# A change to a kernel

A Trainium2 kernel in raw Bass. Each change is traced through the code before it is run; then its result is given, and at the end why.

## The inputs

From the reference program:

~~~python
kernel_name = 'mk_vit_tower_cls_d1_tok_img512_d41d87'
~~~

The reference program's inputs, by name, type and shape:

~~~text
x: float32 [16, 32, 32, 29]
cls_tok: float32 [1, 1, 512]
L0_tok_W: float32 [29, 512]
L0_attn_log_lambda: float32 [128]
L0_attn_B: float32 [128, 512]
L0_attn_C: float32 [512, 128]
L0_attn_log_dt: float32 []
L0_ffn_Wa: float32 [3, 160, 160]
L0_ffn_ba: float32 [3, 160]
L0_ffn_Ws: float32 [3, 160, 160]
L0_ffn_bs: float32 [3, 160]
~~~

## The kernel

This version passes the check below. Parts that the changes do not touch are left out, as marked.

~~~python
import math
from contextlib import ExitStack
import numpy as np
import concourse.bass as bass
from concourse import mybir
F32 = mybir.dt.float32
F32R = mybir.dt.float32r
ALU = mybir.AluOpType
ACT = mybir.ActivationFunctionType
AX = mybir.AxisListType
def position_table(seq_len, d_model):
    position = np.arange(seq_len, dtype=np.float32)[:, None]
    div_term = np.exp(np.arange(0, d_model, 2, dtype=np.float32) * (-math.log(10000.0) / d_model))
    pe = np.zeros((seq_len, d_model), dtype=np.float32)
    pe[:, 0::2] = np.sin(position * div_term)
    pe[:, 1::2] = np.cos(position * div_term)
    return pe
def after(eng, sem, count):
    if isinstance(count, int) and count <= 0:
        return
    eng.wait_ge(sem, count)
SU_CENTRED, SU_BW, SU_CLSVE, SU_CLSN, SU_PARTS, SU_PE, SU_VAR, SU_CLST, SU_CLSU, SU_H, SU_ALL = (
    6, 7, 10, 15, 19, 27, 28, 29, 30, 31, 32)
TS_W, TS_C, TS_R, TS_PE, TS_CLST, TS_CLSU, TS_FFN, TS_CLSH = 1, 2, 3, 3, 12, 13, 14, 15
SA_ROOT, SA_C, SA_EXP, SA_REM, SA_FFN = 3, 4, 14, 15, 17
IDENT, CONSTS = 4, 21
def vit_layer(nc, x, cls_tok, tok_w, log_lambda, B, C, log_dt, Wa, ba, Ws, bs, pe, out):
    P = 128
    BATCH, GRID_H, GRID_W, F = x.shape
    D = tok_w.shape[1]
    NS = B.shape[0]
    TOK = GRID_H * GRID_W
    TPG = 4
    GT = TPG * P
    TILES = TOK // P
    GROUPS = BATCH * TOK // GT
    DC = D // P
    BLK = 32
    NB = P // BLK
    RG = NS + BLK
    GE = Wa.shape[1]
    REM = GE - P
    EPS = 1e-5
    HALF = 0.5
    NIB_A, OPC_ADD, ALU_LO, OP_START = 0, 25, 16, 10
    IN_OP = OP_START + OPC_ADD
    X_OP = 80 + OPC_ADD
    FIELDS, NIB = 4, 16
    YC = X_OP + 2
    RESULT = 100
    OUT_LO, CARRY = 128, 160
    LO_ROW = 8
    NFEAT = 9
    KF = 2 * 2 * NFEAT
    MAGIC = 1.5 * 2.0 ** 23
    assert D == 512 and NS == P and F <= BLK - 1 and TILES == 2 * TPG and REM == 32
    xf = x.rearrange("b h w f -> (b h w) f")
    pipes = ((Wa, ba), (Ws, bs))
    ctx = ExitStack()
    with ctx:
        def sb(name, shape, dt=F32):
            return ctx.enter_context(nc.sbuf_tensor(name, shape, dt))
        def sem(name):
            return ctx.enter_context(nc.semaphore(name))
# ... lines 65 to 74 left out
        CT = sb("CT", [P, D])
        w_feat = sb("w_feat", [KF, 8, P], F32R)
        w2_main = sb("w2_main", [P, 2, P])
        w2_main_rem = sb("w2_main_rem", [P, 2, REM])
        w2_rem_main = sb("w2_rem_main", [P, 2, P])
        w2_rem = sb("w2_rem", [P, P])
        w3 = sb("w3", [P, 3, REM])
        b3 = sb("b3", [3 * REM, 1])
        b3_lo = sb("b3_lo", [3 * REM, 1])
        lo_row = sb("lo_row", [3 * REM, 1])
        pick3 = sb("pick3", [3 * REM, 6], F32R)
        nib_w = sb("nib_w", [P, FIELDS, NIB])
        hot = sb("hot", [P, NIB])
        ones4 = sb("ones4", [P, TPG])
        pick_hi = sb("pick_hi", [3 * REM, 6])
        pick_lo = sb("pick_lo", [3 * REM, 6])
        carry_cls = sb("carry_cls", [P, 1])
        B_sb = sb("B_sb", [P, D])
# ... lines 93 to 98 left out
        BW = sb("BW", [P, DC, RG])
# ... lines 100 to 110 left out
        top1 = sb("top1", [P, 2, GE])
        bot1 = sb("bot1", [REM, 2, GE])
        diag1 = sb("diag1", [P, P])
        spread1 = sb("spread1", [P, 2, P])
# ... lines 115 to 122 left out
        cls_mv = sb("cls_mv", [P, 2])
        cls_ve = sb("cls_ve", [P, 1])
        cls_sd = sb("cls_sd", [P, 1])
        cls_r = sb("cls_r", [P, 4])
# ... lines 127 to 134 left out
        ve1 = sb("ve1", [P, TPG])
        sd1 = sb("sd1", [P, TPG])
        rs1 = sb("rs1", [P, 4, TPG])
        state_raw = sb("state_raw", [P, TPG, NS])
# ... lines 139 to 154 left out
        both = sb("both", [P, TPG, 2])
# ... lines 156 to 161 left out
        hid2 = sb("hid2", [P, 3, GT])
        y3_hi = sb("y3_hi", [3 * REM, GT], F32R)
        y3T = sb("y3T", [3 * REM, GT], F32R)
        y3m = sb("y3m", [P, TPG, 6])
        res = sb("res", [P, TPG, 3])
# ... lines 167 to 174 left out
        bank = [ctx.enter_context(nc.psum_tensor(f"bank{n}", [P, 512], F32)) for n in range(8)]
# ... lines 176 to 184 left out
        const_step = sem("const_step")
        su_v = sem("su_v")
        su_a = sem("su_a")
        su_tp = sem("su_tp")
        su_t = sem("su_t")
        clip_step = sem("clip_step")
        decay_ready = sem("decay_ready")
# ... lines 192 to 210 left out
        y3_parts, y3_rounded, y3_split, y3_ready = (sem(n) for n in ("y3_parts", "y3_rounded", "y3_split", "y3_ready"))
        l3_step = sem("l3_step")
        p3 = [sem(f"p3_{n}") for n in range(8)]
        o_scaled, o_done = sem("o_scaled"), sem("o_done")
        o_stored = [sem("o_stored0"), sem("o_stored1")]
        block = ctx.enter_context(nc.Block())
        def load_x(eng, g, row, par):
            after(eng, x_split, g - 2)
            after(eng, v1[1], g - 2)
            eng.dma_start(x_in[:, par, :, :], xf[bass.ds(row, GT), :].rearrange("(c p) f -> p c f", p=P)
                          ).then_inc(x_loaded[par], 16)
        def store(eng, g, b, half, par):
            after(eng, o_done, g + 1)
            eng.dma_start(out[b, 1 + half * GT:1 + (half + 1) * GT, :].rearrange("(c p) d -> p c d", p=P),
                          o_sb[:, par, :, :]).then_inc(o_stored[par], 16)
        @block.sync
        def _(sp):
# ... lines 228 to 244 left out
            for q in range(2):
                for m, (w, bb) in enumerate(pipes):
                    r = slice(REM * (2 * q + m), REM * (2 * q + m + 1))
                    sp.dma_start(diag1[r, r], w[1, P:GE, P:GE]).then_inc(ld_f1, 16)
                    sp.dma_start(rem0[r, :], w[0, P:GE, :]).then_inc(ld_f0, 16)
                    sp.dma_start(bias_rem[r, :].unsqueeze(2), bb[0:2, P:GE].rearrange("l (p o) -> p l o", o=1),
                                 allow_slow_non_contiguous=True).then_inc(ld_f0, 16)
            for m, (w, bb) in enumerate(pipes):
                for o, row, q in ((0, RESULT, 0), (1, RESULT, 1), (2, RESULT + 1, 1)):
                    col = 2 * o + m
                    r = slice(REM * (2 * q + m), REM * (2 * q + m + 1))
                    sp.dma_start(w3[:, q, col:col + 1], w[2, row, 0:P].unsqueeze(1),
                                 allow_slow_non_contiguous=True).then_inc(ld_f3, 16)
# ... lines 258 to 280 left out
        def _(pool):
# ... lines 282 to 305 left out
            for k in range(3):
                pool.wait_ge(const_step, CONSTS - 6 + 2 * k)
                for pick, base in ((pick_hi, REM * k), (pick_lo, REM * k + LO_ROW)):
                    g.affine_select(out=pick[:, :], in_=pick[:, :], compare_op=ALU.not_equal, fill=1.0, base=-base,
                                    pattern=[[-1, 6]], channel_multiplier=1).then_inc(const_step, 1)
            pool.wait_ge(const_step, CONSTS)
            def split_x(n, par):
                after(pool, x_loaded[par], 16 * n["load"])
                after(pool, xT_ready, n["g"] - 2)
                parts, xin = x_parts[:, par, :, :, :], x_in[:, par, :, :]
                g.tensor_tensor(parts[:, :, 0, 0:F], xin, ones4[:, :].unsqueeze(2).to_broadcast([P, TPG, F]), ALU.mult).then_inc(x_hi, 1)
                g.tensor_copy(parts[:, :, 2, 0:F], xin).then_inc(x_hi, 1)
                after(pool, x_hi, 2 * n["g"])
                g.tensor_tensor(parts[:, :, 1, 0:F], xin, parts[:, :, 0, 0:F].bitcast(F32), ALU.subtract)
                g.tensor_tensor(parts[:, :, 3, 0:F], xin, parts[:, :, 0, 0:F].bitcast(F32), ALU.subtract
                                ).then_inc(x_split, 1)
# ... lines 322 to 334 left out
            pool.wait_ge(su_a, SA_EXP)
            g.tensor_scalar(inv_decay[:, :, :], inv_decay[:, :, :], 1e6, None, ALU.min).then_inc(decay_ready, 1)
            split_x(dict(g=3, load=2), 1)
            split_x(dict(g=4, load=2), 0)
            def write_result(s, par, nt):
                n, T = s + 1, slice(0, nt)
                pool.wait_ge(p3[5], n)
                g.tensor_tensor(active2[:, T], active[:, par, T], active[:, par, T], ALU.add).then_inc(p3[7], 1)
                pool.wait_ge(p3[7], n)
                g.tensor_tensor(is_hot2[:, T, :, :].rearrange("p c o k -> p c (o k)"),
                                is_hot[:, T, :, :].rearrange("p c o k -> p c (o k)"),
                                active2[:, T].unsqueeze(2).to_broadcast([P, nt, 2 * NIB]), ALU.mult).then_inc(p3[6], 1)
                pool.wait_ge(p3[6], n)
                pool.wait_ge(o_scaled, n)
                lo, hi = o_sb[:, par, T, OUT_LO:CARRY], o_sb[:, par, T, CARRY]
                g.tensor_tensor(lo, lo, is_hot2[:, T, :, :].rearrange("p c o k -> p c (o k)"), ALU.add)
                g.tensor_tensor(hi, hi, carry_out[:, T], ALU.add).then_inc(o_done, 1)
            write_result(0, 0, 1)
            split_x(dict(g=5, load=3), 1)
            write_result(1, 1, TPG)
            split_x(dict(g=6, load=3), 0)
            with pool.Fori(2, BATCH - 1) as b:
                for half in range(2):
                    write_result(2 * b - 2 + half, half, TPG)
                    split_x(dict(g=2 * b + 3 + half, load=b + 2), 1 - half)
            for n in range(GROUPS - 4, GROUPS + 1):
                write_result(n, n % 2, TPG)
        @block.scalar
        def _(act):
            a = nc.scalar
            act.dma_start(ll_col[:, 0:1], log_lambda.unsqueeze(1)).then_inc(ld_lam, 16)
            act.dma_start(ll_row[:, :], log_lambda.unsqueeze(0).to_broadcast([P, NS])).then_inc(ld_lam, 16)
            act.dma_start(ll_col[:, 1:2], log_dt.unsqueeze(0).to_broadcast([P, 1])).then_inc(ld_lam, 16)
            act.dma_start(C_sb[:, :, :], C.rearrange("(c p) n -> p c n", p=P)).then_inc(ld_c, 16)
            act.wait_ge(ld_lam, 48)
            a.activation(ll_col[:, :], ll_col[:, :], ACT.Exp).then_inc(su_a, 1)
            a.activation(ll_row[:, :], ll_row[:, :], ACT.Exp).then_inc(su_a, 1)
            act.wait_ge(su_v, SU_CLSVE)
            a.activation(cls_sd[:, :], cls_ve[:, :], ACT.Sqrt).then_inc(su_a, 1)
            act.wait_ge(su_t, TS_C)
            a.copy(CT[:, :], bank[3][:, :]).then_inc(su_a, 1)
            for c in range(TILES):
                act.wait_ge(su_tp, c + 1)
                if c >= 2:
                    act.wait_ge(su_t, TS_PE + c - 1)
                a.copy(peT[:, c % 2, :], bank[4 + c % 2][:, :]).then_inc(su_a, 1)
            act.wait_ge(clip_step, 5 + TILES)
            a.activation(decayT[:, :], decayT[:, :], ACT.Exp).then_inc(su_a, 1)
            a.activation(inv_decay[:, :, :], inv_decay[:, :, :], ACT.Exp, scale=-1.0).then_inc(su_a, 1)
            def copy_featT(s):
                n = P if isinstance(s, int) and s == 0 else GT
                act.wait_ge(featT_ready, s + 1)
                a.copy(featT[:, 0:n], ps_T[0:KF, 0:n]).then_inc(featT_copied, 1)
            def relu(s, k):
                n = P if isinstance(s, int) and s == 0 else GT
                act.wait_ge(f_ready[k], s + 1)
                dst = hid1[:, k, 0:n] if k < 5 else hid2[:, k - 5, 0:n]
                a.activation(dst, ps_f[k % 2][:, 0:n], ACT.Relu, bias=bias_rem[:, 1:2] if k == 7 else 0.0
                             ).then_inc(f_relu[k], 1)
            def copy_y3T(s):
                n = P if isinstance(s, int) and s == 0 else GT
                act.wait_ge(y3_parts, s + 1)
                after(act, y3_split, s)
                a.activation(y3_hi[:, 0:n], ps_small[0:3 * REM, 0:n], ACT.Identity, bias=b3_lo[:, 0:1],
                             scale=lo_row[:, 0:1]).then_inc(y3_rounded, 1)
            def copy_xT(g, par):
                act.wait_ge(xT_ready, g)
                after(act, h_ready[TPG - 1], g - 2)
                a.copy(xT[:, par, :], ps_T[:, :]).then_inc(xT_copied, 1)
            def sqrt1(g):
                act.wait_ge(v1[3], g)
                a.activation(sd1[:, :], ve1[:, :], ACT.Sqrt).then_inc(sd1_ready, 1)
            def sqrt2(g, nt):
                act.wait_ge(ve2_ready, g + 1)
                a.activation(sd2[:, 0:nt], ve2[:, 0:nt], ACT.Sqrt).then_inc(sd2_ready, 1)
            def scale_out(s, par, tiles, nstore, last):
                act.wait_ge(scale_ready, s + 1)
                after(act, o_stored[par], 16 * nstore)
                for c in tiles:
                    ins = a.activation(o_sb[:, par, c, :], h1[:, par, c, :], ACT.Identity,
                                       bias=out_bias[:, par, c:c + 1], scale=out_scale[:, par, c:c + 1])
                if last:
                    ins.then_inc(o_scaled, 1)
            def step(s, par, nstore, x_part=True, early=True, mid=True):
                cls = isinstance(s, int) and s == 0
                relu(s, 0)
                relu(s, 1)
                relu(s, 2)
                relu(s, 3)
                if early:
                    sqrt1(s + 2)
                relu(s, 4)
                scale_out(s, par, range(1 if cls else 2), nstore, cls)
                if mid:
                    sqrt2(s + 1, TPG)
                relu(s, 5)
                if not cls:
                    scale_out(s, par, range(2, TPG), nstore, True)
                relu(s, 6)
                if x_part:
                    copy_xT(s + 3, 1 - par)
                relu(s, 7)
                if mid:
                    copy_featT(s + 1)
                copy_y3T(s)
            copy_xT(1, 1)
            act.wait_ge(su_t, TS_FFN)
            a.copy(w2_rem_main[:, :, :], bank[4][:, 0:2 * P].rearrange("p (m k) -> p m k", m=2)).then_inc(su_a, 1)
            a.copy(w_feat[:, 0:4, :], bank[6][0:KF, :].rearrange("p (m k) -> p m k", m=4)).then_inc(su_a, 1)
            a.copy(w_feat[:, 4:8, :], bank[7][0:KF, :].rearrange("p (m k) -> p m k", m=4)).then_inc(su_a, 1)
            sqrt1(1)
            act.wait_ge(ld_f0, 16 * 12)
            copy_xT(2, 0)
            sqrt2(0, 1)
            copy_featT(0)
            act.wait_ge(l3_step, 4)
            step(0, 0, 0)
            step(1, 1, 0)
            step(2, 0, 1)
            with act.Fori(1, BATCH - 2) as b:
                step(2 * b + 1, 1, b)
                step(2 * b + 2, 0, b + 1)
            step(GROUPS - 3, 1, BATCH - 2)
            step(GROUPS - 2, 0, BATCH - 1, x_part=False)
            step(GROUPS - 1, 1, BATCH - 1, x_part=False, early=False)
            step(GROUPS, 0, BATCH, x_part=False, early=False, mid=False)
        @block.vector
        def _(dve):
            v = nc.vector
            done = [0]
            def su(ins):
                done[0] += 1
                ins.then_inc(su_v, 1)
                dve.wait_ge(su_v, done[0])
            dve.wait_ge(ld_b, 16)
            su(v.reduce_sum(mean_b[:, :], B_sb[:, :], axis=AX.X))
            su(v.tensor_scalar(mean_b[:, :], mean_b[:, :], 1.0 / D, None, ALU.mult))
            su(v.tensor_scalar(B_sb[:, :], B_sb[:, :], mean_b[:, 0:1], None, ALU.subtract))
            dve.wait_ge(ld_w, 16 * NB)
            su(v.reduce_sum(mean_w[:, :], W4[:, :], axis=AX.X))
            su(v.tensor_scalar(mean_w[:, :], mean_w[:, :], 1.0 / D, None, ALU.mult))
            su(v.tensor_scalar(W4c[:, :], W4[:, :], mean_w[:, 0:1], None, ALU.subtract))
            assert done[0] == SU_CENTRED
            dve.wait_ge(su_t, TS_W)
            v.tensor_copy(BW[:, :, 0:NS], bank[0][:, :].rearrange("p (c k) -> p c k", c=DC))
            v.tensor_copy(BW[:, :, NS:RG], bank[1][:, :].rearrange("p (c k) -> p c k", c=DC)[:, :, 0:BLK])
            su(v.tensor_copy(W4T[:, :, :], bank[1][:, :].rearrange("p (c k) -> p c k", c=DC)))
            assert done[0] == SU_BW
            dve.wait_ge(ld_cls, 16)
            su(v.bn_stats(cls_st[:, :], cls_sb[:, :]))
            su(v.bn_aggr(cls_mv[:, :], cls_st[:, :]))
            su(v.tensor_scalar(cls_ve[:, :], cls_mv[:, 1:2], EPS, None, ALU.add))
            assert done[0] == SU_CLSVE
            dve.wait_ge(su_a, SA_ROOT)
            su(v.reciprocal(cls_r[:, 0:1], cls_sd[:, :]))
            su(v.tensor_tensor(cls_r[:, 1:2], cls_r[:, 0:1], cls_r[:, 0:1], ALU.mult))
            su(v.scalar_tensor_tensor(cls_r[:, 2:3], cls_r[:, 1:2], -0.5, cls_ve[:, :], ALU.mult, ALU.mult))
            su(v.scalar_tensor_tensor(cls_r[:, 3:4], cls_r[:, 2:3], 1.5, cls_r[:, 0:1], ALU.add, ALU.mult))
            su(v.tensor_scalar(cls_n[:, :], cls_sb[:, :], cls_mv[:, 0:1], cls_r[:, 3:4], ALU.subtract, ALU.mult))
            assert done[0] == SU_CLSN
            v.tensor_copy(w_hi[:, :], W4[:, :])
            su(v.tensor_copy(w_x[0:64, :], W4[0:64, :]))
            v.tensor_tensor(w_x[64:P, :], W4[64:P, :], w_hi[64:P, :].bitcast(F32), ALU.subtract)
            dve.wait_ge(su_t, TS_R)
            su(v.tensor_copy(r_all[:, :], bank[2][:, 0:RG]))
            v.tensor_copy(r_hi[:, :], r_all[:, :])
            su(v.tensor_copy(r_x[0:64, :], r_all[0:64, :]))
            su(v.tensor_tensor(r_x[64:P, :], r_all[64:P, :], r_hi[64:P, :].bitcast(F32), ALU.subtract))
            assert done[0] == SU_PARTS
            for c in range(TILES):
                dve.wait_ge(ld_pe[c // 2], 16)
                v.bn_stats(stat_pe[:, c, :], pe_sb[:, c, :])
                dve.wait_ge(su_t, TS_PE + c + 1)
                v.tensor_copy(pe_state[:, c, :], bank[6 + c % 2][:, 0:NS])
                su(v.tensor_scalar(pe_var[:, c, :], bank[6 + c % 2][:, NS:RG], 2.0, None, ALU.mult))
            assert done[0] == SU_PE
            for c in range(TILES):
                ins = v.bn_aggr(var_pe[:, c, :], stat_pe[:, c, :])
            su(ins)
            assert done[0] == SU_VAR
            dve.wait_ge(su_t, TS_CLST)
            su(v.tensor_copy(clsT[:, :], bank[0][:, :]))
            assert done[0] == SU_CLST
            dve.wait_ge(const_step, CONSTS)
            dve.wait_ge(ld_f1, 16 * 8)
            dve.wait_ge(ld_f0, 16 * 12)
            for q in range(2):
                for m in range(2):
                    k, r = 2 * q + m, slice(REM * (2 * q + m), REM * (2 * q + m + 1))
                    v.tensor_copy(spread1[:, q, REM * k:REM * (k + 1)], top1[:, m, P:GE])
                    v.tensor_copy(zf[:, k, m, q:q + 3:2], top0[:, m, 0:2])
                    v.tensor_copy(zf[:, k, m, 4:8].rearrange("p (o d) -> p o d", d=2),
                                  top0[:, m, IN_OP:IN_OP + 2].unsqueeze(2).to_broadcast([P, 2, 2]))
                    v.tensor_copy(zf[:, k, m, 8:9], bias_main[:, 0, m:m + 1])
                    v.tensor_copy(zf[:, 5 + q, m, 8:9], bias_main[:, 1, m:m + 1])
                    v.tensor_copy(zf[r, 4, m, q:q + 3:2], rem0[r, 0:2])
                    v.tensor_copy(zf[r, 4, m, 4:8].rearrange("p (o d) -> p o d", d=2),
                                  rem0[r, IN_OP:IN_OP + 2].unsqueeze(2).to_broadcast([REM, 2, 2]))
                    v.tensor_copy(zf[r, 4, m, 8:9], bias_rem[r, 0:1])
                    v.tensor_copy(zf[r, 7, m, 8:9], bias_rem[r, 1:2]).then_inc(spread_done, 1)
            dve.wait_ge(spread_done, 4)
            v.tensor_copy(zr[:, :, :, 0, :], zf[:, :, :, :]).then_inc(spread_done, 1)
            dve.wait_ge(spread_done, 5)
            v.tensor_tensor(zr[:, :, :, 1, :], zf[:, :, :, :], zr[:, :, :, 0, :].bitcast(F32),
                            ALU.subtract).then_inc(spread_done, 1)
            dve.wait_ge(su_t, TS_CLSU)
            v.tensor_copy(stateT_cls[:, :], bank[3][:, 0:P])
            su(v.tensor_copy(carry_cls[:, :], bank[3][:, 0:1]))
            assert done[0] == SU_CLSU
            def u_1(g, tile0):
                dve.wait_ge(u_ready, g)
                v.tensor_tensor(q_prod[:, 0:3, :], u3[:, :, NS:NS + F], pe_var[:, tile0:tile0 + 3, 0:F], ALU.add)
                v.tensor_tensor(q_prod[:, 3:4, :], u1[:, :, NS:NS + F], pe_var[:, tile0 + 3:tile0 + 4, 0:F], ALU.add
                                ).then_inc(var_read, 1)
            def u_2(g, par):
                dve.wait_ge(var_read, g)
                v.tensor_tensor(q_prod[:, :, :], q_prod[:, :, :], x_in[:, par, :, :], ALU.mult).then_inc(v1[1], 1)
            def u_3(g):
                dve.wait_ge(v1[1], g)
                v.reduce_sum(q_sum[:, :], q_prod[:, :, :], axis=AX.X).then_inc(v1[0], 1)
            def u_4(g, tile0):
                dve.wait_ge(v1[0], g)
                v.scalar_tensor_tensor(ve1[:, :], q_sum[:, :], 1.0 / D, var_pe[:, tile0:tile0 + TPG, 1], ALU.mult, ALU.add
                                       ).then_inc(v1[2], 1)
            def u_5(g):
                dve.wait_ge(v1[2], g)
                v.tensor_scalar(ve1[:, :], ve1[:, :], 0.0, EPS, ALU.max, ALU.add).then_inc(v1[3], 1)
            def u_state(g, tile0):
                v.tensor_tensor(state_raw[:, 3:4, :], u1[:, :, 0:NS], pe_state[:, tile0 + 3:tile0 + 4, :], ALU.add)
                v.tensor_tensor(state_raw[:, 0:3, :], u3[:, :, 0:NS], pe_state[:, tile0:tile0 + 3, :], ALU.add
                                ).then_inc(state_read, 1)
            def newton(k, sems, n, t, sd, ve, nt):
                if k:
                    dve.wait_ge(sems[k - 1], n)
                if k == 0:
                    ins = v.reciprocal(t[:, 0, 0:nt], sd)
                elif k == 1:
                    ins = v.tensor_tensor(t[:, 1, 0:nt], t[:, 0, 0:nt], t[:, 0, 0:nt], ALU.mult)
                elif k == 2:
                    ins = v.scalar_tensor_tensor(t[:, 2, 0:nt], t[:, 1, 0:nt], -0.5, ve, ALU.mult, ALU.mult)
                else:
                    ins = v.scalar_tensor_tensor(t[:, 3, 0:nt], t[:, 2, 0:nt], 1.5, t[:, 0, 0:nt], ALU.add, ALU.mult)
                ins.then_inc(sems[k], 1)
            def newton1(k, g):
                if k == 0:
                    dve.wait_ge(sd1_ready, g)
                newton(k, v1[4:8], g, rs1, sd1[:, :], ve1[:, :], TPG)
            def newton2(k, g, nt):
                if k == 0:
                    dve.wait_ge(sd2_ready, g + 1)
                newton(k, v2[0:4], g + 1, rs2, sd2[:, 0:nt], ve2[:, 0:nt], nt)
            def u_scale(g, tile0, c):
                if c == 0:
                    dve.wait_ge(v1[7], g)
                    after(dve, scan_ready, g - 1)
                ins = v.scalar_tensor_tensor(state_in[:, c, :], state_raw[:, c, :], rs1[:, 3, c:c + 1],
                                             inv_decay[:, tile0 + c, :], ALU.mult, ALU.mult)
                if c == TPG - 1:
                    ins.then_inc(state_scaled, 1)
            def early_b(g, par, tile0):
                start = carry_cls[:, 0:1] if par else carry[:, 1, TPG - 1:TPG]
                after(dve, h_ready[TPG - 1], g - 2)
                dve.wait_ge(scan_ready, g)
                v.tensor_tensor_scan(carry[:, par, :], ones4[:, :], ps_scan[:, P - 1:GT:P], start, ALU.mult, ALU.add
                                     ).then_inc(carry_ready, 1)
                for c in range(TPG):
                    if c == 1:
                        dve.wait_ge(carry_ready, g)
                    ins = v.scalar_tensor_tensor(stateT[:, par, c * P:(c + 1) * P], ps_scan[:, c * P:(c + 1) * P],
                                                 start if c == 0 else carry[:, par, c - 1:c],
                                                 decayT[:, (tile0 + c) * P:(tile0 + c + 1) * P], ALU.add, ALU.mult)
                ins.then_inc(stateT_ready, 1)
            def h_add(g, par, tile0, c):
                if c == 0:
                    after(dve, o_scaled, g - 1)
                dve.wait_ge(h_ready[c], g)
                v.tensor_tensor(h1[:, par, c, :], ps_h[c % 2][:, :], pe_sb[:, tile0 + c, :], ALU.add
                                ).then_inc(h_added[c], 1)
            def h_bn(g, par, c):
                dve.wait_ge(h_added[c], g)
                ins = v.bn_stats(st2[:, c, :], h1[:, par, c, :])
                if c == TPG - 1:
                    ins.then_inc(h_stat, 1)
            def h_aggregate(g, nt):
                v.memset(feat[:, 0:nt, NFEAT - 1:NFEAT].bitcast(F32), 1.0)
                for c in range(nt):
                    ins = v.bn_aggr(mv2[:, c, :], st2[:, c, :])
                ins.then_inc(v2[4], 1)
            def h_eps(g, nt):
                dve.wait_ge(v2[4], g + 1)
                v.tensor_scalar(ve2[:, 0:nt], mv2[:, 0:nt, 1], EPS, None, ALU.add).then_inc(ve2_ready, 1)
            def h_norm(g, par, nt):
                T = slice(0, nt)
                dve.wait_ge(v2[3], g + 1)
                v.tensor_scalar(out_scale[:, par, T], rs2[:, 3, T], 1.0, None, ALU.add)
                v.scalar_tensor_tensor(out_bias[:, par, T], mv2[:, T, 0], -1.0, rs2[:, 3, T], ALU.mult, ALU.mult
                                       ).then_inc(scale_ready, 1)
            def h_y(g, par, nt):
                for c in range(nt):
                    ins = v.tensor_scalar(y[:, c, :], h1[:, par, c, 0:YC], mv2[:, c, 0:1], rs2[:, 3, c:c + 1],
                                          ALU.subtract, ALU.mult)
                ins.then_inc(y_done, 1)
            def features(g, par, nt):
                n, T = g + 1, slice(0, nt)
                dve.wait_ge(y_done, n)
                fields = y[:, T, ALU_LO:ALU_LO + FIELDS * NIB]
                weights = nib_w[:, :, :].rearrange("p f k -> p (f k)").unsqueeze(1).to_broadcast([P, nt, FIELDS * NIB])
                v.scalar_tensor_tensor(first_hit[:, T, :, :].rearrange("p c f k -> p c (f k)"), fields, HALF, weights,
                                       ALU.is_gt, ALU.mult).then_inc(hits_done, 1)
                v.tensor_scalar(marks[:, T, :], y[:, T, 0:3], HALF, None, ALU.is_gt).then_inc(marks_done, 1)
                v.tensor_copy(feat[:, T, 4:8:2], y[:, T, X_OP:X_OP + 2]).then_inc(op_hi_done, 1)
                dve.wait_ge(hits_done, n)
                v.reduce_max(hit_max[:, T, :], first_hit[:, T, :, :], axis=AX.X).then_inc(max_done, 1)
                dve.wait_ge(marks_done, n)
                v.tensor_tensor(both[:, T, :], marks[:, T, 1:3], marks[:, T, 0:1].to_broadcast([P, nt, 2]), ALU.mult
                                ).then_inc(both_done, 1)
                dve.wait_ge(op_hi_done, n)
                v.tensor_tensor(feat[:, T, 5:8:2], y[:, T, X_OP:X_OP + 2], feat[:, T, 4:8:2].bitcast(F32), ALU.subtract)
                dve.wait_ge(max_done, n)
                v.tensor_scalar(hit_pos[:, T, :], hit_max[:, T, :], -1.0, float(NIB), ALU.mult, ALU.add
                                ).then_inc(pos_done, 1)
                dve.wait_ge(both_done, n)
                v.tensor_copy(masks[:, par, T, 0], both[:, T, 0])
                v.tensor_tensor(masks[:, par, T, 1], both[:, T, 1], both[:, T, 0], ALU.is_gt).then_inc(masks_done, 1)
                dve.wait_ge(pos_done, n)
                v.scalar_tensor_tensor(feat[:, T, 0:4], hit_max[:, T, :], 0.0, hit_pos[:, T, :], ALU.is_gt, ALU.mult
                                       ).then_inc(feat_done, 1)
                dve.wait_ge(masks_done, n)
                after(dve, o_done, g - 1)
                v.tensor_tensor(active[:, par, T], masks[:, par, T, 0], masks[:, par, T, 1], ALU.add)
                dve.wait_ge(feat_done, n)
                after(dve, featT_ready, g)
                for m in range(2):
                    ins = v.tensor_tensor(
                        feat_rows[:, T, m * KF // 2:(m + 1) * KF // 2].rearrange("p c (d f) -> p c d f", d=2),
                        feat[:, T, :].bitcast(F32).unsqueeze(2).to_broadcast([P, nt, 2, NFEAT]),
                        masks[:, par, T, m:m + 1].unsqueeze(3).to_broadcast([P, nt, 2, NFEAT]), ALU.mult)
                ins.then_inc(rows_ready, 1)
            def split_y3(s, n):
                dve.wait_ge(y3_rounded, s + 1)
                v.scalar_tensor_tensor(y3T[:, 0:n], ps_small[0:3 * REM, 0:n], b3[:, 0:1], y3_hi[:, 0:n].bitcast(F32),
                                       ALU.add, ALU.subtract).then_inc(y3_split, 1)
            def k_step(k, s, par, nt):
                n, T = s + 1, slice(0, nt)
                if k == 0:
                    dve.wait_ge(y3_ready, n)
                    ins = v.tensor_tensor(y3m[:, T, :].rearrange("p c (o m) -> p c o m", m=2),
                                          ps_y[:, T, :].rearrange("p c (o m) -> p c o m", m=2),
                                          masks[:, par, T, :].unsqueeze(2).to_broadcast([P, nt, 3, 2]), ALU.mult)
                    ins.then_inc(p3[0], 1)
                    return
                dve.wait_ge(p3[k - 1], n)
                if k == 1:
                    ins = v.tensor_tensor(res[:, T, :], y3m[:, T, 0:6:2], y3m[:, T, 1:6:2], ALU.add)
                elif k == 2:
                    ins = v.tensor_scalar(res_c[:, T, :], res[:, T, 0:2], 0.0, float(NIB - 1), ALU.max, ALU.min)
                elif k == 3:
                    after(dve, o_done, s)
                    v.tensor_scalar(carry_out[:, T], res[:, T, 2], HALF, None, ALU.is_gt)
                    ins = v.tensor_scalar(res_up[:, T, :], res_c[:, T, :], MAGIC, None, ALU.add)
                elif k == 4:
                    ins = v.tensor_scalar(res_int[:, T, :], res_up[:, T, :], -MAGIC, None, ALU.add)
                else:
                    ins = v.tensor_tensor(is_hot[:, T, :, :],
                                          hot[:, :].unsqueeze(1).unsqueeze(1).to_broadcast([P, nt, 2, NIB]),
                                          res_int[:, T, :].unsqueeze(3).to_broadcast([P, nt, 2, NIB]), ALU.is_equal)
                ins.then_inc(p3[k], 1)
            def step(s, par, early=True, mid=True):
                cls = isinstance(s, int) and s == 0
                nt_before = 1 if isinstance(s, int) and s == 1 else TPG
                mt, et, mp = TPG * par, TPG * (1 - par), 1 - par
                k = lambda n: None if cls else k_step(n, s - 1, 1 - par, nt_before)
                if not cls:
                    split_y3(s - 1, nt_before * P)
                if not mid:
                    for n in range(6):
                        k(n)
                    return
                g = s + 2
                h_add(s + 1, mp, mt, 0)
                h_bn(s + 1, mp, 0)
                h_add(s + 1, mp, mt, 1)
                k(0)
                h_bn(s + 1, mp, 1)
                k(1)
                if early:
                    u_1(g, et)
                k(2)
                if early:
                    u_2(g, par)
                k(3)
                h_add(s + 1, mp, mt, 2)
                k(4)
                if early:
                    u_3(g)
                    u_state(g, et)
                    u_4(g, et)
                k(5)
                if early:
                    u_5(g)
                h_add(s + 1, mp, mt, 3)
                h_bn(s + 1, mp, 2)
                if early:
                    newton1(0, g)
                h_bn(s + 1, mp, 3)
                if early:
                    newton1(1, g)
                dve.wait_ge(h_stat, s + 1)
                h_aggregate(s + 1, TPG)
                if early:
                    newton1(2, g)
                h_eps(s + 1, TPG)
                if early:
                    newton1(3, g)
                for n in range(4):
                    if early:
                        u_scale(g, et, n)
                    newton2(n, s + 1, TPG)
                h_norm(s + 1, mp, TPG)
                h_y(s + 1, mp, TPG)
                features(s + 1, mp, TPG)
                if early:
                    early_b(g, par, et)
            u_1(1, 0)
            u_2(1, 1)
            u_3(1)
            u_4(1, 0)
            u_5(1)
            u_state(1, 0)
            for n in range(4):
                newton1(n, 1)
            dve.wait_ge(decay_ready, 1)
            for c in range(TPG):
                u_scale(1, 0, c)
            dve.wait_ge(su_t, TS_CLSH)
            su(v.tensor_tensor(h1[:, 0, 0, :], bank[4][:, :], cls_sb[:, :], ALU.add))
            assert done[0] == SU_H
            v.bn_stats(st2[:, 0, :], h1[:, 0, 0, :]).then_inc(h_aggr, 1)
            dve.wait_ge(h_aggr, 1)
            h_aggregate(0, 1)
            h_eps(0, 1)
            for n in range(4):
                newton2(n, 0, 1)
            h_norm(0, 0, 1)
            h_y(0, 0, 1)
            features(0, 0, 1)
            dve.wait_ge(su_t, TS_FFN)
            v.tensor_copy(w2_main[:, :, :], bank[5][:, 0:2 * P].rearrange("p (m k) -> p m k", m=2))
            v.tensor_copy(w2_main_rem[:, :, :], bank[5][:, 256:256 + 2 * REM].rearrange("p (m k) -> p m k", m=2))
            su(v.tensor_copy(w2_rem[:, :], bank[5][:, 320:320 + P]))
            assert done[0] == SU_ALL
            dve.wait_ge(ld_f3, 16 * 24)
            v.reduce_max(lo_row[:, :], pick_lo[:, :], axis=AX.X).then_inc(l3_step, 1)
            v.tensor_tensor(pick3[:, :], pick_hi[:, :], pick_lo[:, :], ALU.add).then_inc(l3_step, 1)
            v.tensor_copy(w3[:, :, LO_ROW:LO_ROW + 6], w3[:, :, 0:6]).then_inc(l3_step, 1)
            dve.wait_ge(l3_step, 3)
            v.tensor_tensor(b3_lo[:, :], b3[:, :], lo_row[:, :], ALU.mult).then_inc(l3_step, 1)
            early_b(1, 1, 0)
            step(0, 0)
            step(1, 1)
            step(2, 0)
            with dve.Fori(1, BATCH - 1) as b:
                step(2 * b + 1, 1)
                step(2 * b + 2, 0)
            step(GROUPS - 1, 1, early=False)
            step(GROUPS, 0, early=False, mid=False)
            split_y3(GROUPS, GT)
            for n in range(6):
                k_step(n, GROUPS, 0, TPG)
        @block.tensor
        def _(pe_):
            t = nc.tensor
            tile = lambda c: slice(c * P, (c + 1) * P)
            count = [0]
            def su(ins):
                count[0] += 1
                ins.then_inc(su_t, 1)
            pe_.wait_ge(const_step, IDENT)
            pe_.wait_ge(su_v, SU_CENTRED)
            for c in range(DC):
                t.transpose(bank[0][:, tile(c)], B_sb[:, tile(c)], ident[:, :])
            for c in range(DC):
                ins = t.transpose(bank[1][:, tile(c)], W4c[:, tile(c)], ident[:, :])
            su(ins)
            assert count[0] == TS_W
            pe_.wait_ge(ld_c, 16)
            for c in range(DC):
                ins = t.transpose(bank[3][:, tile(c)], C_sb[:, c, :], ident[:, :])
            su(ins)
            assert count[0] == TS_C
            pe_.wait_ge(su_v, SU_BW)
            for c in range(DC):
                ins = t.matmul(bank[2][:, 0:RG], W4T[:, c, :], BW[:, c, :], start=(c == 0), stop=(c == DC - 1))
            su(ins)
            assert count[0] == TS_R
            for k in range(TILES + 1):
                if k < TILES:
                    pe_.wait_ge(ld_pe[k // 2], 16)
                    if k >= 2:
                        pe_.wait_ge(su_a, SA_C + k - 1)
                    for c in range(DC):
                        ins = t.transpose(bank[4 + k % 2][:, tile(c)], pe_sb[:, k, tile(c)], ident[:, :])
                    ins.then_inc(su_tp, 1)
                if k >= 1:
                    pe_.wait_ge(su_a, SA_C + k)
                    if k >= 3:
                        pe_.wait_ge(su_v, SU_PARTS + k - 2)
                    for c in range(DC):
                        ins = t.matmul(bank[6 + (k - 1) % 2][:, 0:RG], peT[:, (k - 1) % 2, tile(c)], BW[:, c, :],
                                       start=(c == 0), stop=(c == DC - 1))
                    su(ins)
            pe_.wait_ge(su_v, SU_CLSN)
            for c in range(DC):
                ins = t.transpose(bank[0][:, tile(c)], cls_n[:, tile(c)], ident[:, :])
            su(ins)
            assert count[0] == TS_CLST
            pe_.wait_ge(const_step, CONSTS)
            def early_x(g, par):
                pe_.wait_ge(x_split, g)
                after(pe_, featT_copied, g - 2)
                for c in range(TPG):
                    ins = t.transpose(ps_T[:, tile(c)], x_parts[:, par, c, :, :].rearrange("p n k -> p (n k)").bitcast(F32),
                                      ident[:, :])
                ins.then_inc(xT_ready, 1)
            def early_u(g, par):
                pe_.wait_ge(xT_copied, g)
                after(pe_, state_read, g - 1)
                after(pe_, p3[0], g - 2)
                for c in range(TPG):
                    ins = t.matmul(u3[:, c, :] if c < 3 else ps_small[:, 0:RG], xT[:, par, tile(c)], r_x[:, :],
                                   start=True, stop=True)
                ins.then_inc(u_ready, 1)
            def early_s(g):
                pe_.wait_ge(state_scaled, g)
                after(pe_, stateT_ready, g - 1)
                for c in range(TPG):
                    ins = t.matmul(ps_scan[:, tile(c)], state_in[:, c, :], tri[:, :], start=True, stop=True)
                ins.then_inc(scan_ready, 1)
            def mid_h(g, par, c):
                if c == 0:
                    pe_.wait_ge(stateT_ready, g)
                if c >= 2:
                    pe_.wait_ge(h_added[c - 2], g)
                else:
                    after(pe_, h_added[c + 2], g - 1)
                t.matmul(ps_h[c % 2][:, :], xT[:, par, tile(c)], w_x[:, :], start=True, stop=False)
                t.matmul(ps_h[c % 2][:, :], stateT[:, par, tile(c)], CT[:, :], start=False, stop=True
                         ).then_inc(h_ready[c], 1)
            def back_f(s, nt):
                pe_.wait_ge(rows_ready, s + 1)
                after(pe_, xT_copied, min(s + 2, GROUPS) if isinstance(s, int) else s + 2)
                for c in range(nt):
                    ins = t.transpose(ps_T[:, tile(c)], feat_rows[:, c, :].bitcast(F32),
                                      ident[:, :])
                ins.then_inc(featT_ready, 1)
            def bank_free(s, k):
                if k >= 2:
                    pe_.wait_ge(f_relu[k - 2], s + 1)
                else:
                    after(pe_, f_relu[k + 6], s)
            def back_1(s, k, n):
                if k == 0:
                    pe_.wait_ge(featT_copied, s + 1)
                bank_free(s, k)
                t.matmul(ps_f[k % 2][:, 0:n], w_feat[:, k, :], featT[:, 0:n], start=True, stop=True).then_inc(f_ready[k], 1)
            def back_2(s, q, n):
                k = 5 + q
                bank_free(s, k)
                o = ps_f[k % 2][:, 0:n]
                t.matmul(o, w_feat[:, k, :], featT[:, 0:n], start=True, stop=False)
                for m in range(2):
                    t.matmul(o, w2_main[:, m, :], hid1[:, 2 * q + m, 0:n], start=False, stop=False)
                pe_.wait_ge(f_relu[4], s + 1)
                t.matmul(o, w2_rem_main[:, q, :], hid1[:, 4, 0:n], start=False, stop=True).then_inc(f_ready[k], 1)
            def back_2r(s, n):
                bank_free(s, 7)
                o = ps_f[1][:, 0:n]
                t.matmul(o, w2_rem[:, :], hid1[:, 4, 0:n], start=True, stop=False)
                for k in range(4):
                    ins = t.matmul(ps_f[1][REM * k:REM * (k + 1), 0:n], w2_main_rem[:, k % 2, :], hid1[:, k, 0:n],
                                   start=False, stop=True)
                ins.then_inc(f_ready[7], 1)
            def back_3(s, n, early_g):
                pe_.wait_ge(f_relu[7], s + 1)
                after(pe_, state_read, early_g)
                after(pe_, p3[0], s)
                for k in range(3):
                    ins = t.matmul(ps_small[REM * k:REM * (k + 1), 0:n], w3[:, k, :], hid2[:, k, 0:n], start=True, stop=True)
                ins.then_inc(y3_parts, 1)
            def back_4(s, nt):
                pe_.wait_ge(y3_split, s + 1)
                for c in range(nt):
                    ins = t.matmul(ps_y[:, c, :], y3T[:, tile(c)], pick3[:, :], start=True, stop=True)
                ins.then_inc(y3_ready, 1)
            def step(s, par, x_part=True, early=True, mid=True):
                cls = isinstance(s, int) and s == 0
                n = P if cls else GT
                back_1(s, 0, n)
                back_1(s, 1, n)
                if mid:
                    mid_h(s + 1, 1 - par, 0)
                if mid:
                    mid_h(s + 1, 1 - par, 1)
                if not cls:
                    back_4(s - 1, 1 if isinstance(s, int) and s == 1 else TPG)
                if mid:
                    mid_h(s + 1, 1 - par, 2)
                if early:
                    early_u(s + 2, par)
                back_1(s, 2, n)
                back_1(s, 3, n)
                if mid:
                    mid_h(s + 1, 1 - par, 3)
                back_1(s, 4, n)
                back_2(s, 0, n)
                back_2(s, 1, n)
                if x_part:
                    early_x(s + 3, 1 - par)
                back_2r(s, n)
                if early:
                    early_s(s + 2)
                if mid:
                    back_f(s + 1, TPG)
                back_3(s, n, s + 2 if early else GROUPS)
            pe_.wait_ge(su_v, SU_CLST)
            for c in range(DC):
                ins = t.matmul(bank[3][:, 0:P], BW[:, c, 0:NS], clsT[:, tile(c)], start=(c == 0), stop=(c == DC - 1))
            su(ins)
            assert count[0] == TS_CLSU
            early_x(1, 1)
            early_u(1, 1)
            pe_.wait_ge(ld_f1, 16 * 8)
            pe_.wait_ge(spread_done, 6)
            pe_.wait_ge(su_v, SU_PE)
            for m in range(2):
                t.transpose(bank[5][:, tile(m)], top1[:, m, 0:P], ident[:, :])
                t.transpose(bank[5][:, 256 + REM * m:256 + REM * (m + 1)], bot1[:, m, 0:P], ident[0:REM, 0:REM])
                t.transpose(bank[4][:, tile(m)], spread1[:, m, :], ident[:, :])
            t.transpose(bank[5][:, 320:320 + P], diag1[:, :], ident[:, :])
            for k in range(8):
                ins = t.transpose(bank[6 + k // 4][0:KF, tile(k % 4)],
                                  zr[:, k, :, :, :].rearrange("p m d f -> p (m d f)").bitcast(F32), ident[:, :])
            su(ins)
            assert count[0] == TS_FFN
            pe_.wait_ge(su_v, SU_CLSU)
            pe_.wait_ge(su_a, SA_REM)
            su(t.matmul(bank[4][:, :], stateT_cls[:, :], CT[:, :], start=True, stop=True))
            assert count[0] == TS_CLSH
            early_s(1)
            early_x(2, 0)
            pe_.wait_ge(su_v, SU_ALL)
            back_f(0, 1)
            pe_.wait_ge(l3_step, 4)
            step(0, 0)
            step(1, 1)
            step(2, 0)
            with pe_.Fori(1, BATCH - 2) as b:
                step(2 * b + 1, 1)
                step(2 * b + 2, 0)
            step(GROUPS - 3, 1)
            step(GROUPS - 2, 0, x_part=False)
            step(GROUPS - 1, 1, x_part=False, early=False)
            step(GROUPS, 0, x_part=False, early=False, mid=False)
            back_4(GROUPS, TPG)
_INS = ["x", "cls_tok", "L0_tok_W", "L0_attn_log_lambda", "L0_attn_B", "L0_attn_C", "L0_attn_log_dt",
        "L0_ffn_Wa", "L0_ffn_ba", "L0_ffn_Ws", "L0_ffn_bs"]
def kernel(**inputs):
    import concourse.bacc as bacc
    from concourse.bass_utils import run_bass_kernel_spmd
    nc = bacc.Bacc("TRN2", target_bir_lowering=False, num_devices=1)
    arrays, args = {}, []
    def give(name, a):
        arrays[name] = a
        args.append(nc.dram_tensor(name, a.shape, mybir.dt.from_np(a.dtype), kind="ExternalInput").ap())
    for name in _INS:
        a = np.ascontiguousarray(inputs[name])
        give(f"in_{name}", a.reshape(1) if a.ndim == 0 else a)
    batch, height, width, _ = arrays["in_x"].shape
    d_model = arrays["in_L0_tok_W"].shape[1]
    give("pe", position_table(height * width, d_model))
    out = nc.dram_tensor("out", (batch, height * width + 1, d_model), F32, kind="ExternalOutput").ap()
    vit_layer(nc, *args, out)
    r = run_bass_kernel_spmd(nc, [arrays], core_ids=[0])
    return r.results[0]["out"]
~~~

## The check

Each version is built for the chip and then run in the instruction-level simulator with its race detector on. The run must end, and the outputs must be finite and agree with the reference within bounds. A version can fail by a data race, a semaphore race, a deadlock, NaN or inf, wrong values, a read of memory that it has not written, or a refusal by the build. The simulator fills memory that was never written with NaN and refuses most reads of bytes that still belong to an earlier tile.

## Change 1, to the kernel above

~~~diff
--- before.py
+++ after.py
@@ -437,16 +437,17 @@
                 if mid:
                     copy_featT(s + 1)
                 copy_y3T(s)
+            a.activation(sd1[:, 0:1], cls_ve[:, :], ACT.Sqrt)
             copy_xT(1, 1)
             act.wait_ge(su_t, TS_FFN)
             a.copy(w2_rem_main[:, :, :], bank[4][:, 0:2 * P].rearrange("p (m k) -> p m k", m=2)).then_inc(su_a, 1)
             a.copy(w_feat[:, 0:4, :], bank[6][0:KF, :].rearrange("p (m k) -> p m k", m=4)).then_inc(su_a, 1)
             a.copy(w_feat[:, 4:8, :], bank[7][0:KF, :].rearrange("p (m k) -> p m k", m=4)).then_inc(su_a, 1)
             sqrt1(1)
+            sqrt2(0, 1)
+            copy_xT(2, 0)
+            copy_featT(0)
             act.wait_ge(ld_f0, 16 * 12)
-            copy_xT(2, 0)
-            sqrt2(0, 1)
-            copy_featT(0)
             act.wait_ge(l3_step, 4)
             step(0, 0, 0)
             step(1, 1, 0)
@@ -773,23 +774,23 @@
             dve.wait_ge(h_aggr, 1)
             h_aggregate(0, 1)
             h_eps(0, 1)
+            dve.wait_ge(su_t, TS_FFN)
+            v.tensor_copy(w2_main[:, :, :], bank[5][:, 0:2 * P].rearrange("p (m k) -> p m k", m=2))
+            v.tensor_copy(w2_main_rem[:, :, :], bank[5][:, 256:256 + 2 * REM].rearrange("p (m k) -> p m k", m=2))
+            su(v.tensor_copy(w2_rem[:, :], bank[5][:, 320:320 + P]))
+            assert done[0] == SU_ALL
+            early_b(1, 1, 0)
             for n in range(4):
                 newton2(n, 0, 1)
             h_norm(0, 0, 1)
             h_y(0, 0, 1)
             features(0, 0, 1)
-            dve.wait_ge(su_t, TS_FFN)
-            v.tensor_copy(w2_main[:, :, :], bank[5][:, 0:2 * P].rearrange("p (m k) -> p m k", m=2))
-            v.tensor_copy(w2_main_rem[:, :, :], bank[5][:, 256:256 + 2 * REM].rearrange("p (m k) -> p m k", m=2))
-            su(v.tensor_copy(w2_rem[:, :], bank[5][:, 320:320 + P]))
-            assert done[0] == SU_ALL
             dve.wait_ge(ld_f3, 16 * 24)
             v.reduce_max(lo_row[:, :], pick_lo[:, :], axis=AX.X).then_inc(l3_step, 1)
             v.tensor_tensor(pick3[:, :], pick_hi[:, :], pick_lo[:, :], ALU.add).then_inc(l3_step, 1)
             v.tensor_copy(w3[:, :, LO_ROW:LO_ROW + 6], w3[:, :, 0:6]).then_inc(l3_step, 1)
             dve.wait_ge(l3_step, 3)
             v.tensor_tensor(b3_lo[:, :], b3[:, :], lo_row[:, :], ALU.mult).then_inc(l3_step, 1)
-            early_b(1, 1, 0)
             step(0, 0)
             step(1, 1)
             step(2, 0)
@@ -929,13 +930,18 @@
             def step(s, par, x_part=True, early=True, mid=True):
                 cls = isinstance(s, int) and s == 0
                 n = P if cls else GT
+                if cls:
+                    mid_h(1, 1, 0)
+                    mid_h(1, 1, 1)
+                    back_f(0, 1)
+                    pe_.wait_ge(su_v, SU_ALL)
+                    pe_.wait_ge(l3_step, 4)
                 back_1(s, 0, n)
                 back_1(s, 1, n)
-                if mid:
-                    mid_h(s + 1, 1 - par, 0)
-                if mid:
-                    mid_h(s + 1, 1 - par, 1)
                 if not cls:
+                    if mid:
+                        mid_h(s + 1, 1 - par, 0)
+                        mid_h(s + 1, 1 - par, 1)
                     back_4(s - 1, 1 if isinstance(s, int) and s == 1 else TPG)
                 if mid:
                     mid_h(s + 1, 1 - par, 2)
@@ -982,9 +988,6 @@
             assert count[0] == TS_CLSH
             early_s(1)
             early_x(2, 0)
-            pe_.wait_ge(su_v, SU_ALL)
-            back_f(0, 1)
-            pe_.wait_ge(l3_step, 4)
             step(0, 0)
             step(1, 1)
             step(2, 0)
~~~

### Trace

1. The diff, hunk by hunk.
- ACT prologue: a new `a.activation(sd1[:, 0:1], cls_ve[:, :], ACT.Sqrt)` with no increment. `sqrt2(0, 1)` moves ahead of `copy_xT(2, 0)`, and `act.wait_ge(ld_f0, 16 * 12)` moves after `copy_featT(0)`. Touched: `sd1`, `cls_ve`, `sd2`, `xT`, `featT`, `ps_T`.
- DVE prologue: the three bank[5] copies (SU_ALL) and `early_b(1, 1, 0)` move between `h_eps(0, 1)` and `newton2(n, 0, 1)`. Touched: bank[5], `ps_scan`, `carry`, `stateT`.
- PE `step`: for `cls`, `mid_h(1, 1, 0)`, `mid_h(1, 1, 1)`, `back_f(0, 1)` and the SU_ALL and l3_step waits go first. For other s, the order is rewritten under `if not cls`.
- PE prologue: the SU_ALL wait, `back_f(0, 1)` and the l3_step wait are removed.

2. New Sqrt, input side. `cls_ve` is written once, by the DVE tensor_scalar that brings su_v to SU_CLSVE = 10. ACT executed `act.wait_ge(su_v, SU_CLSVE)` earlier in its stream, so the bytes exist. Both operands are [P, 1] fp32 in SBUF, legal for ScalarE.

3. New Sqrt, output side. Does it collide with `sqrt1(1)`, which writes all of `sd1`? The Trainium skill (TensorE page) states ScalarE's queue is strict FIFO. A semaphore chain also exists: `copy_xT(1, 1)` follows the new instruction and increments xT_copied. PE `early_u(1, 1)` waits xT_copied >= 1 and raises u_ready. DVE u_1..u_5 then raise v1[3], for which `sqrt1(1)` waits. The only reader of `sd1`, newton1 with k = 0, waits sd1_ready >= 1, raised by `sqrt1`. The extra value in column 0 is overwritten before any read.

4. The moved ld_f0 wait. Of the ACT instructions it passes, `sqrt2` reads `ve2`, `copy_xT` and `copy_featT` read `ps_T`. `bias_rem` is first read on ACT in `relu(s, 7)` inside `step(0, 0, 0)`, still after the wait. DVE has its own `dve.wait_ge(ld_f0, 16 * 12)`.

5. DVE, moved bank[5] copies. They follow `dve.wait_ge(su_t, TS_FFN)` = 14, and TS_CLSH = 15 was already met. `done` goes from SU_H = 31 to 32 = SU_ALL, so the assert holds. The destination weights are read by PE only in back_2 and back_2r, after the relocated `pe_.wait_ge(su_v, SU_ALL)`.

6. DVE, moved `early_b(1, 1, 0)`. With par = 1, `start` is `carry_cls`, produced by `su(...)` with its own wait. `after(dve, h_ready[TPG - 1], -1)` emits nothing. It waits scan_ready >= 1. `decayT` was exponentiated before SA_EXP; DVE has `dve.wait_ge(decay_ready, 1)`, which Pool raises after su_a >= SA_EXP. Inside, c == 1 waits carry_ready >= 1 before reading `carry`. Nothing it writes is read or written by newton2(0), h_norm(0), h_y(0) or features(0). Pending statistics survive: newton2 reads `ve2` and `sd2` after sd2_ready >= 1, which follows ve2_ready.

7. Does the earlier `mid_h(1, 1, 0)` overwrite a bank still holding setup results? The alias lines for `ps_h` are left out, so each setup bank is tested. It waits stateT_ready >= 1, the last instruction of early_b. On DVE's queue the bank[5] copies precede that, with an explicit su wait. The bank[4] read into `h1` is also behind an su wait (SU_H). ACT's bank[4] copy is covered by PE's own `pe_.wait_ge(su_a, SA_REM)`. Banks 0 to 3 are covered by SU_CLST, SU_PE, SA_REM and SU_CLSU.

8. Banks 6 and 7 remain: ACT copies them to `w_feat`, and formerly featT_copied >= 1 stood between them and mid_h. Is that cover lost? The copies precede `sqrt1(1)` on ACT. sd1_ready lets newton1(0, 1) run, then u_scale raises state_scaled, PE `early_s(1)` raises scan_ready, early_b raises stateT_ready. So both copies are finished before mid_h writes, whichever bank `ps_h` names.

9. mid_h operands. `xT[:, 1]` is behind xT_copied >= 1 in early_u(1, 1); `CT` is behind SA_REM; `w_x` is behind SU_PE, past SU_PARTS. For c = 0 and 1, `after(pe_, h_added[c + 2], 0)` emits nothing, right for the first use. h_ready[0] and h_ready[1] still rise once each.

10. `ps_T` sequence. `early_x(2, 0)` writes it after xT_copied >= 1. `back_f(0, 1)` waits rows_ready >= 1 and xT_copied >= min(2, GROUPS) = 2, so ACT has finished copy_xT(2, 0). copy_featT(0) waits featT_ready >= 1. early_x(3, 1), later in step 0, needs featT_copied >= 1. No two users overlap in that bank.

11. Is there a wait cycle?
- ACT: sqrt1(1), then sqrt2(0, 1) on ve2_ready, which DVE raises before its bank[5] and scan waits.
- DVE: early_b waits scan_ready 1; PE issues early_s(1) after TS_CLSH on state_scaled, already raised. early_x(2, 0) needs x_split 2 only, a Pool result independent of step 0. Then sd2_ready is available.
- PE: mid_h gets stateT_ready before DVE waits for sd2_ready. back_f gets rows_ready after features(0) and xT_copied 2 from ACT.
- ACT copy_featT(0) then passes, and DVE raises l3_step to 4 after ld_f3, without needing PE. PE and ACT both pass l3_step >= 4. No cycle appears.

12. `back_1(0, 0, P)` follows SU_ALL and waits featT_copied >= 1, which is behind the `w_feat` copies on ACT. `ps_f` therefore starts in a free bank. Next, mid_h(1, 1, 2) waits h_added[0] >= 1 from DVE step(0), whose h_add needs only h_ready[0] >= 1. early_u(2, 0) then follows it on PE, as before.

13. Other trips. For s = 1 the order is back_1, back_1, mid_h(2, 0, 0), mid_h(2, 0, 1), back_4(0, 1), the old order. In the Fori, s is not an int, so `cls` is false and the order is unchanged. For s = GROUPS, mid is false and back_4(GROUPS - 1) still runs.

14. Weighing. The riskiest new access is mid_h's write to `ps_h` ahead of the SU_ALL and featT_copied waits; it is closed by `pe_.wait_ge(stateT_ready, g)` through the chain in steps 7 and 8. No unordered access, unfilled read, changed count or cycle was found. Forecast: the version passes.

Verdict before the run: it passes the check (chance of passing: 93 in 100).

### Result

The version passed the check.

## Why change 1 passed

A near version failed with a data race:

~~~text
PsumBankConflict: PSUM bank conflict (core 0): DVE READ(bank5) and the earlier PE WRITE(bank5) both use PSUM bank 5, partitions 0-31, and nothing orders them: the earlier instruction is PE instruction #124 and engine DVE is only synchronized with PE instructions through #116.
Prior Instruction I-1882 :  PE Matmult out=[dt.float32@bank5_set:[[512, 128], [1, 512]]] in=[dt.float32@CT_set:[[512, 128], [1, 512]], dt.float32@stateT_set+640:[[1024, 128], [1, 128]]] start_tensor_calc=False stop_tensor_calc=True tile_size=(128, 128) tile_position=(0, 0)  update:S[h_ready1]++1
[cut]
~~~

From that version to this one:

~~~diff
--- before.py
+++ after.py
@@ -775,4 +775,9 @@
             h_aggregate(0, 1)
             h_eps(0, 1)
+            dve.wait_ge(su_t, TS_FFN)
+            v.tensor_copy(w2_main[:, :, :], bank[5][:, 0:2 * P].rearrange("p (m k) -> p m k", m=2))
+            v.tensor_copy(w2_main_rem[:, :, :], bank[5][:, 256:256 + 2 * REM].rearrange("p (m k) -> p m k", m=2))
+            su(v.tensor_copy(w2_rem[:, :], bank[5][:, 320:320 + P]))
+            assert done[0] == SU_ALL
             early_b(1, 1, 0)
             for n in range(4):
@@ -781,9 +786,4 @@
             h_y(0, 0, 1)
             features(0, 0, 1)
-            dve.wait_ge(su_t, TS_FFN)
-            v.tensor_copy(w2_main[:, :, :], bank[5][:, 0:2 * P].rearrange("p (m k) -> p m k", m=2))
-            v.tensor_copy(w2_main_rem[:, :, :], bank[5][:, 256:256 + 2 * REM].rearrange("p (m k) -> p m k", m=2))
-            su(v.tensor_copy(w2_rem[:, :], bank[5][:, 320:320 + P]))
-            assert done[0] == SU_ALL
             dve.wait_ge(ld_f3, 16 * 24)
             v.reduce_max(lo_row[:, :], pick_lo[:, :], axis=AX.X).then_inc(l3_step, 1)
~~~

The weak place is `mid_h(1, 1, 1)`, now ahead of `pe_.wait_ge(su_v, SU_ALL)`. It writes `ps_h[1]`, which the message places in bank 5, where setup left the weights that DVE copies out as `w2_main`, `w2_main_rem` and `w2_rem`. The call's waits are `pe_.wait_ge(stateT_ready, g)` in the preceding `mid_h(1, 1, 0)` and an `after` on a count of 0, which emits nothing.

In this version the three copies, closed by the `su` wait, stand before `early_b(1, 1, 0)`, whose last instruction raises `stateT_ready`. So that one wait also proves bank 5 drained.

In the near version the copies came after `features(0, 0, 1)`, while `early_b(1, 1, 0)` already stood before `newton2`. `stateT_ready` could then rise with the copies still to come. The message shows this: the earlier PE write carries `S[h_ready1]++1` and reads `CT` and `stateT`, and DVE's later read of bank 5 has no order with it. Which of the three copies read is not printed.

The kernel before the change had the copies late too; there the SU_ALL wait stood before `step(0, 0)`, hence before every `mid_h`.

The deciding rule is the PSUM page's: two engines on one bank and quadrant need a semaphore between them. The message applies it.

The trace in hindsight. Step 7 decided it: the bank[5] copies precede `early_b` on DVE with an `su` wait, so `stateT_ready` covers them. The near version's run confirms that this order is needed. Steps 7, 8 and 12 touch the left-out alias lines; 7 and 8 tested every setup bank instead of guessing, and the message now settles that `ps_h[1]` is bank 5. Step 12's free bank for `ps_f` leaned on those lines, and step 11 on Pool lines not all printed. The pass settles both for the simulator. On a chip: not run.

To carry over. When a PE write is moved ahead of a wait that covered a PSUM bank's setup readers, check that the semaphore it still waits for is raised only after every such reader, and that those readers stand before that increment on their queue.
